# A change to a kernel

A Trainium2 kernel in raw Bass. Each change is traced through the code before it is run; then its result is given, and at the end why.

## The inputs

From the reference program:

~~~python
kernel_name = 'mk_lm_tower_d1_tok_ids256_r4_1c4cf9'
~~~

The reference program's inputs, by name, type and shape:

~~~text
x: int32 [8, 256]
L0_tok_byte_embed: float32 [64, 32]
L0_tok_channel_embed: float32 [4, 32]
L0_tok_start_token: float32 [32]
L0_tok_in_w: float32 [64, 32]
L0_tok_in_b: float32 [64]
L0_tok_conv_w: float32 [6, 64, 64, 3]
L0_tok_conv_b: float32 [6, 64]
L0_tok_pw_w: float32 [6, 64, 64]
L0_tok_pw_b: float32 [6, 64]
L0_tok_out1_w: float32 [64, 64]
L0_tok_out1_b: float32 [64]
L0_tok_out2_w: float32 [64, 64]
L0_tok_out2_b: float32 [64]
L0_attn_Q: float32 [8, 64, 64]
L0_attn_E: float32 [8, 64, 64]
L0_ffn_ln1_w: float32 [64]
L0_ffn_ln2_w: float32 [64]
L0_ffn_wq: float32 [64, 64]
L0_ffn_wk: float32 [32, 64]
L0_ffn_wv: float32 [32, 64]
L0_ffn_wo: float32 [64, 64]
L0_ffn_router_w: float32 [8, 64]
L0_ffn_w1: float32 [8, 170, 64]
L0_ffn_w2: float32 [8, 64, 170]
L0_ffn_w3: float32 [8, 170, 64]
~~~

## The kernel

This version passes the check below. Parts that the changes do not touch are left out, as marked.

~~~python
import concourse.bass as bass
from concourse import mybir
from contextlib import ExitStack
import numpy as np
B, T, C, V, EMB = 8, 256, 64, 64, 32
LAYERS, TAPS, PAD = 6, 3, 64
HEADS = 8
NH, NKV, HD = 4, 2, 16
NE, HID, MAIN = 8, 170, 128
REM = HID - MAIN
PAIRS, TILES, P = 4, 16, 128
CH = NE + NE // 2
NEG = -1e30
ATT_SCALE, FFN_SCALE = 64.0, 16.0
def tower(nc, x, tcn_w, tcn_b, out2_b, emb, in_b, attn_q, attn_e, qkv_w, wo_t, ln1, ln2, router,
          w1m, w1r, w3m, w3r, w2m, w2r, cos_t, sin_t, out):
    f32, f16, bf16, i32 = mybir.dt.float32, mybir.dt.float16, mybir.dt.bfloat16, mybir.dt.int32
    ALU = mybir.AluOpType
    ACT = mybir.ActivationFunctionType
    AX = mybir.AxisListType.X
    NBLK = 3 * LAYERS + LAYERS + 2
    ctx = ExitStack()
    with ctx:
        def sb(name, shape, dt=f32):
            return ctx.enter_context(nc.sbuf_tensor(name, shape, dt))
        def sem(name):
            return ctx.enter_context(nc.semaphore(name))
        bank = [ctx.enter_context(nc.psum_tensor(f"bank{i}", [P, 512], f32)) for i in range(8)]
        NW, NX = NBLK * P, 4 * (PAD + T)
# ... lines 30 to 54 left out
        L = sb("L", [P, TILES, V])
# ... lines 56 to 79 left out
        NWO = NH * C + NH
# ... lines 81 to 100 left out
        rw = sb("rw", [P, NE])
        rwh = sb("rwh", [P, 2, NE], f16)
        w1s = sb("w1s", [P, CH, P])
        w1h = sb("w1h", [P, 2, CH, P], f16)
        w3h = sb("w3h", [P, 2, CH, P], f16)
        w2s = sb("w2s", [P, NE, C])
        w2x = sb("w2x", [P, NE // 2, P])
        x2 = idx[:, :, :].rearrange("p a b -> p (a b)").bitcast(f32).rearrange("p (g c) -> p g c", c=C)
        fTs = onehot[:, :, :].rearrange("p a b -> p (a b)").bitcast(f16).rearrange("p (g c) -> p g c", c=P)
        lg = sb("lg", [P, 2, 4, NE])
        ge = sqr[:, 0, :, :].rearrange("p a (i j) -> p a i j", j=NE)
        gt = sqr[:, 1, :, :].rearrange("p a (i j) -> p a i j", j=NE)
        lowidx = sb("lowidx", [P, NE, NE])
        gate = sb("gate", [P, TILES, NE])
        sil = qT[:, :, 3, :]
        moe = qst[:, :, :, :, :, :].rearrange("p a b c d e -> p (a b c d e)")[:, 0:2 * 2 * NE * C].bitcast(f32) \
            .rearrange("p (a e c) -> p a e c", a=2, e=NE)
        fin = L
        names = ["ld_tok", "ld_emb", "ld_tcn0", "ld_tcn1", "ld_attn", "ld_ffn", "ld_w1", "ld_w3", "ld_w2", "stored",
# ... lines 120 to 123 left out
                 "M_ps", "M_ready", "q_ps", "q_ready", "om_ps", "om_ready", "o_ps", "o_ready", "e_ps", "h2_ready",
                 "var2_ready", "rstd2_ready", "q1_ready", "rinv_ready", "hr_ready", "hsplit_ready", "trh_ps", "hTs_ready",
                 "qkv_ps", "rope_ready", "v_ready", "split_ready", "stk_ps", "stk_ready", "p1_ps", "max_ready",
                 "nms_ready", "nmT_ps", "nmT_ready", "p2_ps", "exp2_ready", "y_ps", "y_ready", "yT_ps", "yT_ready",
                 "wo_ps", "x2_ready", "ym_ready", "ss_ready", "r2_ready", "fs_ready", "fsplit_ready", "trf_ps", "fTs_ready",
                 "rt_ps", "rexp_in", "rexp_ready", "gate_ready", "a_ps", "b_ps", "sil_ready", "hh_ready", "w2_ps",
                 "mix_ready", "fin_ready", "wts_ready", "w1cast", "hx_ready", "last_ready", "wt_zero_low", "wt_zero_high"]
        S = {n: sem(n) for n in names}
        QKV_BANK = (5, 5, 2, 0)
        STACK_B = {0: (6, 7), 2: (8, 9), 3: (10, 11), 4: (12, 13), 5: (14, 15)}
        def stack_bank(g):
            return g % 2 if g < 6 else 1
        block = ctx.enter_context(nc.Block())
        def xrows(half):
            return x[4 * half:4 * half + 4, 0:T - 1]
        @block.sync
        def _(sp):
            for half in range(2):
                sp.dma_start(idx[64 * half:64 * half + 64, :, 1:T],
# ... lines 143 to 177 left out
            for n, (wm, wr, s) in enumerate(((w1m, w1r, "ld_w1"), (w3m, w3r, "ld_w3"))):
                if n:
                    sp.wait_ge(S["w1cast"], 1)
                for half in range(2):
                    q = slice(64 * half, 64 * half + 64)
                    sp.dma_start(w1s[q, 0:NE, :], wm[:, :, :]).then_inc(S[s], 16)
                    sp.dma_start(w1s[q, NE:CH, :].rearrange("c k (two r) -> c (k two) r", two=2)[:, :, 0:REM],
                                 wr[:, :, :]).then_inc(S[s], 16)
# ... lines 186 to 195 left out
        def _(pool):
            n = [0]
            def link(ins):
                n[0] += 1
                ins.then_inc(S["gchain"], 1)
                pool.wait_ge(S["gchain"], n[0])
            made = [0]
            def const(ins):
                made[0] += 1
                ins.then_inc(S["consts"], 1)
                pool.wait_ge(S["consts"], made[0])
# ... lines 207 to 212 left out
            nc.gpsimd.memset(w2x[:, :, :], 0.0).then_inc(S["memz"], 1)
            nc.gpsimd.memset(w1s[:, NE:CH, :], 0.0).then_inc(S["memz"], 1)
            pool.wait_ge(S["memz"], 2)
            link(nc.gpsimd.memset(wo_sb[:, :], 0.0))
# ... lines 217 to 248 left out
            def split(dst, src, ready):
                link(nc.gpsimd.tensor_copy(dst[:, :, 0, :], src))
                nc.gpsimd.tensor_tensor(dst[:, :, 1, :], src, dst[:, :, 0, :], ALU.subtract).then_inc(S[ready], 1)
            def inverse_root(dst, src, p, before, ready):
                g4 = slice(4 * p, 4 * p + 4)
                pool.wait_ge(S[before], p + 1)
                nc.gpsimd.tensor_tensor(stat[:, dst, g4], stat[:, src, g4], neghalf[:, 0:4], ALU.pow) \
                    .then_inc(S[ready], 1)
            def variance_root(p):
                inverse_root(4, 3, p, "var_ready", "rstd_ready")
            def first_split(p):
                pool.wait_ge(S["s_ready"], p + 1)
                if p >= 2:
                    pool.wait_ge(S["tr16_ps"], p - 1)
                split(shl[:, p % 2], s2[:, p % 2, :, 0, :], "shl_ready")
            def first_h(p):
                g4 = slice(4 * p, 4 * p + 4)
                pool.wait_ge(S["ln_ready"], 1)
                nc.gpsimd.tensor_tensor(h[:, g4, :], L[:, g4, :], stat[:, 1, g4].unsqueeze(2)
                                        .to_broadcast([P, 4, V]), ALU.subtract).then_inc(S["h_ready"], 1)
            def variance2_root(p):
                inverse_root(12, 11, p, "var2_ready", "rstd2_ready")
            def square2_root(p):
                inverse_root(6, 5, p, "q1_ready", "rinv_ready")
            def second_split(p):
                pool.wait_ge(S["hr_ready"], p + 1)
                if p:
                    pool.wait_ge(S["trh_ps"], p)
                split(shlB[:, :, :, :], hrB[:, :, :], "hsplit_ready")
            def third_root(p):
                inverse_root(8, 7, p, "ss_ready", "r2_ready")
            def third_split(p):
                pool.wait_ge(S["fs_ready"], p + 1)
                if p >= 2:
                    pool.wait_ge(S["trf_ps"], p - 1)
                split(shl[:, p % 2], s2[:, p % 2, :, 0, :], "fsplit_ready")
            def head_sum(b):
                pool.wait_ge(S["ym_ready"], 2 * b + 2)
                m = ym[:, b % 2, :, :, :]
                link(nc.gpsimd.tensor_tensor(m[:, :, 0:2, :], m[:, :, 0:2, :], m[:, :, 2:4, :], ALU.add))
                link(nc.gpsimd.tensor_tensor(m[:, :, 0, :], m[:, :, 0, :], m[:, :, 1, :], ALU.add))
                nc.gpsimd.tensor_tensor(x2[:, 2 * b:2 * b + 2, :], m[:, :, 0, :], xf[:, 2 * b:2 * b + 2, :],
                                        ALU.add).then_inc(S["x2_ready"], 1)
                pool.wait_ge(S["x2_ready"], b + 1)
# ... lines 293 to 301 left out
                    if p:
                        variance2_root(p - 1)
                if s == 2 and p:
                    square2_root(p - 1)
                if s == 3:
                    if p:
                        second_split(p - 1)
                    if p + 2 < PAIRS:
                        variance_root(p + 2)
            variance2_root(PAIRS - 1)
            square2_root(PAIRS - 1)
            second_split(PAIRS - 1)
            for b in range(1, B + 1):
                if b in (5, 6):
                    third_split(b - 5)
                head_sum(b - 1)
                if b in (4, 5, 7):
                    third_root((b - 3) // 2)
            third_split(2)
            third_root(PAIRS - 1)
            third_split(PAIRS - 1)
            for p in range(PAIRS):
                g4 = slice(4 * p, 4 * p + 4)
                nc.gpsimd.tensor_tensor(hx[:, g4, :], h[:, g4, :], x2[:, g4, :], ALU.add).then_inc(S["hx_ready"], 1)
                pool.wait_ge(S["hx_ready"], p + 1)
            for g in range(TILES - 4):
                pool.wait_ge(S["mix_ready"], g + 1)
                m = moe[:, g % 2, :, :]
# ... lines 330 to 334 left out
        def _(act):
            def conv_gelu(l, gm):
                act.wait_ge(S["conv_ps"], 2 * l + gm + 1)
                if l:
                    act.wait_ge(S["pw_ps"], 2 * (l - 1) + gm + 1)
                nc.scalar.activation(hid1[:, gm, :], bank[gm][:, :], ACT.Gelu,
                                     bias=bt[:, l:l + 1]).then_inc(S["hid_ready"], 1)
            def pw_gelu(l, gm):
                act.wait_ge(S["pw_ps"], 2 * l + gm + 1)
                if l:
                    act.wait_ge(S["x_ready"], 2 + 2 * (l - 1) + gm + 1)
                nc.scalar.activation(hid2[:, gm, :], bank[2 + gm][:, :], ACT.Gelu,
                                     bias=bt[:, LAYERS + l:LAYERS + l + 1]).then_inc(S["pw_gelu"], 1)
# ... lines 348 to 357 left out
            def exponentials(p):
                act.wait_ge(S["lsub_ready"], p + 1)
                if p >= 2:
                    act.wait_ge(S["lsum_ready"], p - 1)
                nc.scalar.activation(ex[:, p % 2, :, :], L[:, 4 * p:4 * p + 4, :], ACT.Exp) \
                    .then_inc(S["exp_ready"], 1)
# ... lines 364 to 373 left out
            def turned_rows(p):
                act.wait_ge(S["tr32_ps"], p + 1)
                for hf in range(2):
                    q = slice(64 * hf, 64 * hf + 64)
                    r = nc.scalar.copy(bdT[q, 8 * p:8 * p + 8, q], bank[0][q, :].rearrange("p (a u) -> p a u", u=64))
                r.then_inc(S["bdT_ready"], 1)
                act.wait_ge(S["tr16_ps"], p + 1)
                nc.scalar.copy(sTs[:, 4 * p:4 * p + 4, :].rearrange("p a b -> p (a b)"),
                               bank[1][:, 0:256].bitcast(f16)).then_inc(S["sTs_ready"], 1)
            def outer_out(p):
                act.wait_ge(S["M_ps"], p + 1)
                for hf in range(2):
                    q = slice(64 * hf, 64 * hf + 64)
                    r = nc.scalar.copy(bdM[q, 2 * p:2 * p + 2, :, q],
                                       bank[1][q, 0:384].rearrange("p (b k j) -> p b k j", b=2, k=3))
                r.then_inc(S["M_ready"], 1)
            def q_out(p, a):
                act.wait_ge(S["q_ps"], 4 * p + a + 1)
                if p >= 2:
                    act.wait_ge(S["o_ps"], 4 * (p - 1))
                nc.scalar.mul(qT[:, p % 2, a, :], bank[2 + a % 2][:, :], 1.0 / ATT_SCALE).then_inc(S["q_ready"], 1)
            def o_out(g):
                act.wait_ge(S["o_ps"], g + 1)
                if g >= 2:
                    act.wait_ge(S["e_ps"], g - 1)
                nc.scalar.copy(oT[:, g % 2, :, :].rearrange("p a (cc t) -> p cc a t", cc=2),
                               bank[6][:, :].rearrange("p (cc a t) -> p cc a t", cc=2, a=4)) \
                    .then_inc(S["o_ready"], 1)
            def h_rows(p):
                act.wait_ge(S["trh_ps"], p + 1)
                nc.scalar.copy(hTs[:, 4 * p:4 * p + 4, :].rearrange("p a b -> p (a b)"),
                               bank[QKV_BANK[p]][:, 0:256].bitcast(f16)).then_inc(S["hTs_ready"], 1)
            def stacked(g):
                act.wait_ge(S["stk_ps"], g + 1)
                nc.scalar.copy(qkT[:, g, :, :].rearrange("p a b -> p (a b)"),
                               bank[stack_bank(g)][0:96, 0:384].bitcast(bf16)).then_inc(S["stk_ready"], 1)
# ... lines 410 to 434 left out
            def probs(b, u):
                act.wait_ge(S["p2_ps"], 3 * b + u + 1)
                if b >= 2:
                    act.wait_ge(S["y_ps"], b - 1)
                nc.scalar.activation(pT[:, b % 2, u, :], bank[5 + (3 * b + u) % 2][:, :],
                                     ACT.Exp).then_inc(S["exp2_ready"], 1)
            def y_rows(b):
                act.wait_ge(S["y_ps"], b + 1)
                if b >= 2:
                    act.wait_ge(S["wo_ps"], 2 * b - 2)
                nc.scalar.copy(yT[:, b % 2, :], bank[7][:, 0:T]).then_inc(S["yT_ready"], 1)
            def f_rows(p, b_):
                act.wait_ge(S["trf_ps"], p + 1)
                nc.scalar.copy(fTs[:, 4 * p:4 * p + 4, :].rearrange("p a b -> p (a b)"),
                               bank[b_][:, 0:256].bitcast(f16)).then_inc(S["fTs_ready"], 1)
            def router_exp(p):
                act.wait_ge(S["rexp_in"], p + 1)
                nc.scalar.activation(lg[:, p % 2, :, :], lg[:, p % 2, :, :], ACT.Exp).then_inc(S["rexp_ready"], 1)
            h_rows(2)
            stacked(4)
            stacked(5)
            for b in range(B + 1):
                if b >= 1:
                    y_rows(b - 1)
                if b in STACK_B:
                    stacked(STACK_B[b][0])
                if b in (6, 7):
                    f_rows(b - 6, 1)
                if b in (7, 8):
                    router_exp(b - 7)
                for u in range(3):
                    if u == 2 and b in STACK_B:
                        stacked(STACK_B[b][1])
                    if b < B:
                        probs(b, u)
                if b == 1:
                    h_rows(3)
            for n in range(PAIRS):
                for k in range(NE // 2):
                    for i in range(3):
                        u = CH * n + 3 * k + i
                        if (n, k, i) == (0, 0, 2):
                            f_rows(2, 6)
                        if (n, k, i) == (1, 1, 1):
                            f_rows(3, 4)
                        if (n, k, i) == (2, 1, 2):
                            router_exp(2)
# ... lines 482 to 488 left out
        def _(dve):
            n = [0]
            def link(ins):
                n[0] += 1
                ins.then_inc(S["vchain"], 1)
                dve.wait_ge(S["vchain"], n[0])
            V_ = nc.vector
# ... lines 496 to 521 left out
            def residual(l, gm):
                dve.wait_ge(S["pw_gelu"], 2 * l + gm + 1)
                dve.wait_ge(S["conv_ps"], 2 * l + gm + 1)
                V_.tensor_tensor(Xp[:, 2 * gm:2 * gm + 2, PAD:PAD + T], Xp[:, 2 * gm:2 * gm + 2, PAD:PAD + T],
                                 hid2[:, gm, :].rearrange("p (b t) -> p b t", b=2), ALU.add) \
                    .then_inc(S["x_ready"], 1)
            def split16(hi, lo, src, scale, scratch):
                link(V_.tensor_scalar(scratch, src, scale, None, ALU.mult))
                link(V_.tensor_copy(hi, scratch))
                link(V_.tensor_tensor(lo, scratch, hi, ALU.subtract))
            def weights_setup(stage):
# ... lines 533 to 542 left out
                elif stage in (2, 3):
                    dve.wait_ge(S["ld_w1" if stage == 2 else "ld_w3"], 64)
                    dst = w1h if stage == 2 else w3h
                    link(V_.tensor_scalar(w1s[:, :, :], w1s[:, :, :], lns[:, 1:2], FFN_SCALE, ALU.mult, ALU.mult))
# ... lines 547 to 555 left out
            def bc4(ap):
                return ap.unsqueeze(2).to_broadcast([P, 4, V])
            def logits_out(p):
                g4 = slice(4 * p, 4 * p + 4)
                dve.wait_ge(S["logits_ps"], p + 1)
                (V_.tensor_tensor(L[:, g4, :].rearrange("p (hf tt) v -> p tt hf v", hf=2),
                                      bank[4 + p][:, 0:256].rearrange("p (tt hf v) -> p tt hf v", tt=2, hf=2),
                                      b2bc[:, :].unsqueeze(1).unsqueeze(1).to_broadcast([P, 2, 2, V]), ALU.add)
                 .then_inc(S["logits_read"], 1))
            def ln0_a(p):
                g4 = slice(4 * p, 4 * p + 4)
                dve.wait_ge(S["logits_read"], p + 1)
                link(V_.tensor_reduce(stat[:, 2, g4], L[:, g4, :], AX, ALU.max))
                V_.tensor_tensor(L[:, g4, :], L[:, g4, :], bc4(stat[:, 2, g4]), ALU.subtract) \
                    .then_inc(S["lsub_ready"], 1)
                dve.wait_ge(S["lsub_ready"], p + 1)
            def centre(p, src, c_, q_, at, ready):
                g4 = slice(4 * p, 4 * p + 4)
                link(V_.tensor_reduce(stat[:, 2, g4], src, AX, ALU.add))
                link(V_.scalar_tensor_tensor(c_, bc4(stat[:, 2, g4]), -1.0 / V, src, ALU.mult, ALU.add))
                link(V_.tensor_tensor(q_, c_, c_, ALU.mult))
                link(V_.tensor_reduce(stat[:, 9, g4], q_, AX, ALU.add))
                V_.tensor_scalar(stat[:, at, g4], stat[:, 9, g4], 1.0 / V, 1e-5, ALU.mult, ALU.add) \
                    .then_inc(S[ready], 1)
            def ln0_b(p):
                centre(p, L[:, 4 * p:4 * p + 4, :], cen[:, p % 2], sqr[:, p % 2], 3, "var_ready")
            def exp_sum(p):
                dve.wait_ge(S["exp_ready"], p + 1)
                V_.tensor_reduce(stat[:, 0, 4 * p:4 * p + 4], ex[:, p % 2, :, :], AX, ALU.add) \
                    .then_inc(S["lsum_ready"], 1)
# ... lines 586 to 595 left out
            def mask_omega(g):
                dve.wait_ge(S["om_ps"], g + 1)
                if g >= 2:
                    dve.wait_ge(S["o_ps"], g - 1)
                V_.tensor_tensor(om[:, g % 2, :].rearrange("p (a t) -> p a t", t=64),
                                 bank[4][:, :].rearrange("p (a t) -> p a t", t=64),
                                 trimul[:, :].unsqueeze(1).to_broadcast([P, 8, 64]), ALU.mult) \
                    .then_inc(S["om_ready"], 1)
            def ln2_a(p):
                g4 = slice(4 * p, 4 * p + 4)
                dve.wait_ge(S["e_ps"], 4 * p + 4)
                dve.wait_ge(S["h_ready"], p + 1)
                V_.tensor_tensor(h[:, g4, :], h[:, g4, :], bank[7][:, 0:256].rearrange("p (a c) -> p a c", a=4),
                                 ALU.add).then_inc(S["h2_ready"], 1)
                dve.wait_ge(S["h2_ready"], p + 1)
            def ln2_b(p):
                if p:
                    dve.wait_ge(S["hr_ready"], p)
                centre(p, h[:, 4 * p:4 * p + 4, :], cenB[:, :, :], sqrB[:, :, :], 11, "var2_ready")
            def ln2_c(p):
                g4 = slice(4 * p, 4 * p + 4)
                dve.wait_ge(S["rstd2_ready"], p + 1)
                link(V_.tensor_tensor(xf[:, g4, :], cenB[:, :, :], bc4(stat[:, 12, g4]), ALU.mult))
                link(V_.tensor_tensor(stat[:, 10, g4], stat[:, 12, g4], stat[:, 12, g4], ALU.mult))
                link(V_.tensor_tensor(stat[:, 10, g4], stat[:, 10, g4], stat[:, 9, g4], ALU.mult))
                V_.tensor_scalar(stat[:, 5, g4], stat[:, 10, g4], 1.0 / V, 1e-6, ALU.mult, ALU.add) \
                    .then_inc(S["q1_ready"], 1)
            def ln2_d(p):
                g4 = slice(4 * p, 4 * p + 4)
                dve.wait_ge(S["rinv_ready"], p + 1)
                if p:
                    dve.wait_ge(S["hsplit_ready"], p)
                V_.tensor_tensor(hrB[:, :, :], xf[:, g4, :], bc4(stat[:, 6, g4]), ALU.mult) \
                    .then_inc(S["hr_ready"], 1)
            def rotary(p):
                dve.wait_ge(S["qkv_ps"], p + 1)
                src = bank[QKV_BANK[p]][:, :].rearrange("p (a c) -> p a c", a=4)
                qk = src[:, :, 0:96]
                link(V_.tensor_tensor(rope[:, :, :], qk, cos4[:, :, :], ALU.mult))
                for d in range(2):
                    def half(ap, k):
                        return ap.rearrange("p a (n two e) -> p a n two e", two=2, e=8)[:, :, :, k, :]
                    link(V_.tensor_tensor(half(rot[:, :, :], d), half(qk, 1 - d), half(sin4[:, :, :], d), ALU.mult))
                dve.wait_ge(S["consts"], 13)
                V_.tensor_scalar(vaug[:, 4 * p:4 * p + 4, :, 0:HD],
                                 src[:, :, 96:128].rearrange("p a (n e) -> p a n e", e=HD), 1.0 / FFN_SCALE, None,
                                 ALU.mult).then_inc(S["v_ready"], 1)
                link(V_.tensor_tensor(rope[:, :, :], rope[:, :, :], rot[:, :, :], ALU.add))
            def exact_parts(p):
                if p >= 2:
                    dve.wait_ge(S["stk_ps"], 4 * (p - 1))
                r6 = rope[:, :, :].rearrange("p a (n e) -> p a n e", e=HD)
                t6 = rot[:, :, :].rearrange("p a (n e) -> p a n e", e=HD)
                d_ = qst[:, p % 2, :, :, :, :]
                link(V_.tensor_copy(d_[:, :, :, 0, :], r6))
                link(V_.tensor_tensor(t6, r6, d_[:, :, :, 0, :], ALU.subtract))
                link(V_.tensor_copy(d_[:, :, 0:4, 3, :], t6[:, :, 0:4, :]))
                link(V_.tensor_copy(d_[:, :, 4:6, 1, :], t6[:, :, 4:6, :]))
                V_.tensor_tensor(d_[:, :, 0:4, 5, :], t6[:, :, 0:4, :], d_[:, :, 0:4, 3, :], ALU.subtract)
                V_.tensor_tensor(d_[:, :, 4:6, 2, :], t6[:, :, 4:6, :], d_[:, :, 4:6, 1, :], ALU.subtract)
                V_.tensor_copy(d_[:, :, 0:4, 1, :], d_[:, :, 0:4, 0, :])
                V_.tensor_copy(d_[:, :, 0:4, 2, :], d_[:, :, 0:4, 0, :])
                V_.tensor_copy(d_[:, :, 0:4, 4, :], d_[:, :, 0:4, 3, :])
                V_.tensor_copy(d_[:, :, 4:6, 3, :], d_[:, :, 4:6, 0, :])
                V_.tensor_copy(d_[:, :, 4:6, 5, :], d_[:, :, 4:6, 0, :])
                V_.tensor_copy(d_[:, :, 4:6, 4, :], d_[:, :, 4:6, 1, :]).then_inc(S["split_ready"], 1)
                dve.wait_ge(S["split_ready"], p + 1)
# ... lines 663 to 698 left out
            def row_max(b):
                for u in range(3):
                    dve.wait_ge(S["p1_ps"], 3 * b + u + 1)
                    g, h0, nh = (2 * b, 0, 4) if u == 0 else (2 * b + 1, 2 * (u - 1), 2)
                    V_.tensor_reduce(nmx[:, g, h0:h0 + nh],
                                     bank[3 + (3 * b + u) % 2][:, :].rearrange("p (n s) -> p n s", n=nh),
                                     AX, ALU.max, negate=True).then_inc(S["max_ready"], 1)
                dve.wait_ge(S["max_ready"], 3 * b + 3)
                src, d_, r_ = nmx[:, 2 * b:2 * b + 2, :], nms[:, b % 2, :, :, :], nmr[:, b % 2, :, :]
                if b >= 2:
                    dve.wait_ge(S["nmT_ps"], b - 1)
                link(V_.tensor_copy(d_[:, :, :, 0], src))
                link(V_.tensor_tensor(r_, src, d_[:, :, :, 0], ALU.subtract))
                link(V_.tensor_copy(d_[:, :, :, 1], r_))
                V_.tensor_tensor(d_[:, :, :, 2], r_, d_[:, :, :, 1], ALU.subtract).then_inc(S["nms_ready"], 1)
            def max_out(b):
                dve.wait_ge(S["nmT_ps"], b + 1)
                if b >= 2:
                    dve.wait_ge(S["p2_ps"], 3 * b - 3)
                V_.tensor_copy(nmT[:, b % 2, :, :].rearrange("p a b -> p (a b)"),
                               bank[0][0:3 * NH, 0:P].bitcast(bf16)).then_inc(S["nmT_ready"], 1)
            def share(g):
                b = g // 2
                dve.wait_ge(S["wo_ps"], g + 1)
                if b >= 2:
                    dve.wait_ge(S["x2_ready"], b - 1)
                link(V_.reciprocal(rec[:, g, :], bank[2][:, NH * C:NWO]))
                V_.tensor_tensor(ym[:, b % 2, g % 2, :, :], bank[2][:, 0:NH * C].rearrange("p (n c) -> p n c", n=NH),
                                 rec[:, g, :].unsqueeze(2).to_broadcast([P, NH, C]), ALU.mult) \
                    .then_inc(S["ym_ready"], 1)
            def rms_square(p):
                g4 = slice(4 * p, 4 * p + 4)
                dve.wait_ge(S["x2_ready"], 2 * p + 2)
                link(V_.tensor_tensor(sqr[:, p % 2, :, :], x2[:, g4, :], x2[:, g4, :], ALU.mult))
                link(V_.tensor_reduce(stat[:, 10, g4], sqr[:, p % 2, :, :], AX, ALU.add))
                V_.tensor_scalar(stat[:, 7, g4], stat[:, 10, g4], 1.0 / C, 1e-6, ALU.mult, ALU.add) \
                    .then_inc(S["ss_ready"], 1)
            def rms_rows(p):
                g4 = slice(4 * p, 4 * p + 4)
                dve.wait_ge(S["r2_ready"], p + 1)
                if p >= 2:
                    dve.wait_ge(S["fsplit_ready"], p - 1)
                V_.tensor_tensor(s2[:, p % 2, :, 0, :], x2[:, g4, :], bc4(stat[:, 8, g4]), ALU.mult) \
                    .then_inc(S["fs_ready"], 1)
            def b8(ap):
                return ap.unsqueeze(2).to_broadcast([P, 4, NE])
            def router_in(p):
                g4 = slice(4 * p, 4 * p + 4)
                dve.wait_ge(S["rt_ps"], p + 1)
                l_ = lg[:, p % 2, :, :]
                ps = bank[(1, 1, 7, 4)[p]][:, 0:4 * NE].rearrange("p (a e) -> p a e", a=4)
                link(V_.tensor_reduce(stat[:, 10, g4], ps, AX, ALU.max))
                link(V_.tensor_tensor(l_, ps, b8(stat[:, 10, g4]), ALU.subtract))
                V_.tensor_scalar(l_, l_, 1.0 / FFN_SCALE, None, ALU.mult).then_inc(S["rexp_in"], 1)
            def gates(p):
                g4 = slice(4 * p, 4 * p + 4)
                dve.wait_ge(S["rexp_ready"], p + 1)
                l_ = lg[:, p % 2, :, :]
                e_i = l_.unsqueeze(3).to_broadcast([P, 4, NE, NE])
                e_j = l_.unsqueeze(2).to_broadcast([P, 4, NE, NE])
                low = lowidx[:, :, :].unsqueeze(1).to_broadcast([P, 4, NE, NE])
                link(V_.tensor_tensor(gt[:, :, :, :], e_j, e_i, ALU.is_gt))
                link(V_.tensor_tensor(ge[:, :, :, :], e_j, e_i, ALU.is_ge))
                link(V_.tensor_tensor(ge[:, :, :, :], ge[:, :, :, :], low, ALU.mult))
                link(V_.tensor_tensor(ge[:, :, :, :], ge[:, :, :, :], gt[:, :, :, :], ALU.max))
                link(V_.tensor_reduce(gate[:, g4, :], ge[:, :, :, :], AX, ALU.add))
                link(V_.scalar_tensor_tensor(gate[:, g4, :], gate[:, g4, :], 1.5, l_, ALU.is_lt, ALU.mult))
                link(V_.tensor_reduce(stat[:, 10, g4], l_, AX, ALU.add))
                link(V_.tensor_reduce(stat[:, 9, g4], gate[:, g4, :], AX, ALU.add))
                link(V_.scalar_tensor_tensor(stat[:, 9, g4], stat[:, 10, g4], 1e-9, stat[:, 9, g4], ALU.mult, ALU.add))
                link(V_.reciprocal(stat[:, 10, g4], stat[:, 9, g4]))
                V_.tensor_tensor(gate[:, g4, :], gate[:, g4, :], b8(stat[:, 10, g4]), ALU.mult) \
                    .then_inc(S["gate_ready"], 1)
                dve.wait_ge(S["gate_ready"], p + 1)
            row_max(0)
            max_out(0)
            for b in range(B + 1):
                if b + 1 < B:
                    row_max(b + 1)
                if b == 0:
                    ln2_a(3)
                    ln2_b(3)
                    rotary(2)
                if b == 1:
                    ln2_d(3)
                    exact_parts(2)
                if b == 3:
                    rotary(3)
                if b in (5, 6):
                    rms_rows(b - 5)
                if b in (7, 8):
                    router_in(b - 7)
                if b >= 1:
                    share(2 * b - 2)
                if b + 1 < B:
                    max_out(b + 1)
                if b == 0:
                    ln2_c(3)
                if b == 3:
                    exact_parts(3)
                if b >= 1:
                    share(2 * b - 1)
                if b in (4, 5, 7):
                    rms_square((b - 3) // 2)
                if b == 7:
                    gates(0)
            rms_rows(2)
            def mix(g):
                dve.wait_ge(S["w2_ps"], 16 * (g // 4) + 12 + g % 4 + 1)
                if 2 <= g < TILES - 2:
                    dve.wait_ge(S["fin_ready"], g - 1)
                V_.tensor_tensor(moe[:, g % 2, :, :], bank[4 + g % 4][:, :].rearrange("p (e c) -> p e c", e=NE),
                                 gate[:, g, :].unsqueeze(2).to_broadcast([P, NE, C]), ALU.mult) \
                    .then_inc(S["mix_ready"], 1)
            def reduce_rows(g):
                dve.wait_ge(S["mix_ready"], g + 1)
                dve.wait_ge(S["hx_ready"], PAIRS)
                link(V_.tensor_reduce(fin[:, g, :], moe[:, g % 2, :, :].rearrange("p e c -> p c e"), AX, ALU.add))
                V_.tensor_tensor(fin[:, g, :], fin[:, g, :], hx[:, g, :], ALU.add).then_inc(S["last_ready"], 1)
            for n_ in range(PAIRS):
                for k in range(NE // 2):
                    for i in range(3):
# ... lines 821 to 826 left out
                                                sil[:, u % 2, :], ALU.mult, ALU.mult).then_inc(S["hh_ready"], 1)
                        if n_ and 3 * k + i in (1, 2, 3, 4):
                            mix(4 * (n_ - 1) + 3 * k + i - 1)
                        if (n_, k, i) == (0, 1, 0):
                            router_in(2)
                        if (n_, k, i) == (0, 0, 2):
                            rms_square(3)
                        if (n_, k, i) == (0, 2, 0):
                            rms_rows(3)
                        if (n_, k, i) == (0, 3, 0):
                            gates(1)
                        if (n_, k, i) == (2, 0, 2):
                            router_in(3)
                        if (n_, k, i) in ((2, 2, 0), (2, 3, 0)):
                            gates(k)
            for g in range(TILES - 4, TILES):
                mix(g)
                reduce_rows(g)
        @block.tensor
        def _(pe):
            def mm(out_, l_, r_, a, z, skip=False):
                return nc.tensor.matmul(out_, l_, r_, start=a, stop=z, skip_group_check=skip)
            pe.wait_ge(S["embc_ready"], 1)
# ... lines 850 to 920 left out
            def queries(p):
                if p == 0:
                    pe.wait_ge(S["wts_ready"], 1)
                    pe.wait_ge(S["pw_gelu"], 2 * LAYERS)
                for a in range(4):
                    if 4 * p + a >= 2:
                        pe.wait_ge(S["q_ready"], 4 * p + a - 1)
                    rhs = sTs[:, 4 * p:4 * p + 4, :].rearrange("p a b -> p (a b)")
                    for w in range(2):
                        r = mm(bank[2 + a % 2][:, :], qwh[:, w, a, :], rhs, w == 0, w == 1)
                    r.then_inc(S["q_ps"], 1)
            def omega(g):
                p = g // 4
                pe.wait_ge(S["q_ready"], 4 * p + 4)
                pe.wait_ge(S["bdT_ready"], p + 1)
                if g == 0:
                    pe.wait_ge(S["logits_read"], 1)
                if g >= 1:
                    pe.wait_ge(S["om_ready"], g)
# ... lines 940 to 944 left out
            def attend(g):
# ... lines 946 to 949 left out
                if g == 0:
                    pe.wait_ge(S["logits_read"], 3)
                if g >= 1:
                    pe.wait_ge(S["o_ready"], g)
# ... lines 954 to 962 left out
            def project(g):
                pe.wait_ge(S["o_ready"], g + 1)
                if g == 0:
                    pe.wait_ge(S["logits_read"], 4)
                if g % 4 == 0 and g:
                    pe.wait_ge(S["h2_ready"], g // 4)
                for a in range(4):
                    r = mm(bank[7][:, 64 * (g % 4):64 * (g % 4) + 64], oT[:, g % 2, a, :], ew[:, a, :],
                           a == 0, a == 3)
                r.then_inc(S["e_ps"], 1)
            def rows(p):
                pe.wait_ge(S["hsplit_ready"], p + 1)
                before = (("logits_read", 2), ("v_ready", 1), ("q_ready", TILES), ("nmT_ready", 3))[p]
                pe.wait_ge(S[before[0]], before[1])
                b_ = bank[QKV_BANK[p]]
                for a in range(4):
                    r = nc.tensor.transpose(b_[:, 64 * a:64 * a + 64].bitcast(f16),
                                            shlB[:, a, :, :].rearrange("p a b -> p (a b)"), ident16[:, :])
                r.then_inc(S["trh_ps"], 1)
            def qkv(p):
                pe.wait_ge(S["hTs_ready"], p + 1)
                if p == 0:
                    pe.wait_ge(S["w1cast"], 1)
                if p == PAIRS - 1:
                    pe.wait_ge(S["nmT_ready"], 4)
                for a in range(4):
                    for w in range(2):
                        r = mm(bank[QKV_BANK[p]][:, P * a:P * a + P], hTs[:, 4 * p + a, :], qkvh[:, w, :], w == 0, w == 1)
                r.then_inc(S["qkv_ps"], 1)
            def stack(g):
                p = g // 4
                pe.wait_ge(S["split_ready"], p + 1)
                if g < 2:
                    pe.wait_ge(S[("bdT_ready", "M_ready")[g]], PAIRS)
                else:
                    pe.wait_ge(S["stk_ready"], g - 1 if g < 6 else g)
                for n_ in range(6):
                    r = nc.tensor.transpose(bank[stack_bank(g)][0:96, 64 * n_:64 * n_ + 64].bitcast(bf16),
                                            qst[:, p % 2, g % 4, n_, :, :].rearrange("p a b -> p (a b)"),
                                            identb[:, :])
                r.then_inc(S["stk_ps"], 1)
            def scores_for_max(b, u):
                pe.wait_ge(S["stk_ready"], 2 * b + (1 if u == 0 else 2))
                U = 3 * b + u
                if U == 0:
                    pe.wait_ge(S["consts"], 14)
                    pe.wait_ge(S["q_ready"], TILES)
                if U == 1:
                    pe.wait_ge(S["om_ready"], TILES)
                if U >= 2:
                    pe.wait_ge(S["max_ready"], U - 1)
                o = bank[3 + U % 2]
                if u == 0:
                    mm(o[:, :], identb[:, :], mask_t[:, :, :].rearrange("p a b -> p (a b)"), True, False)
                    for n_ in range(NH):
                        r = mm(o[:, P * n_:P * n_ + P], qkT[:, 2 * b, n_, :], qkT[:, 2 * b, NH + n_ // 2, :],
                               False, n_ == NH - 1)
                else:
                    for i in range(2):
                        n_ = 2 * (u - 1) + i
                        mm(o[:, T * i:T * i + T].rearrange("p (a s) -> p a s", a=2),
                           qkT[:, 2 * b + 1, n_, :], qkT[:, 2 * b:2 * b + 2, NH + n_ // 2, :], True, False)
                        r = mm(o[:, T * i + P:T * i + T], identb[:, :], mask_t[:, 0, :], False, True)
                r.then_inc(S["p1_ps"], 1)
            def max_rows(b):
                pe.wait_ge(S["nms_ready"], b + 1)
                if b:
                    pe.wait_ge(S["nmT_ready"], b)
                if b == 0:
                    pe.wait_ge(S["stk_ready"], 5)
                if b == 3:
                    pe.wait_ge(S["hTs_ready"], PAIRS)
                if b == 4:
                    pe.wait_ge(S["v_ready"], PAIRS)
                for a in range(2):
                    r = nc.tensor.transpose(bank[0][0:3 * NH, 64 * a:64 * a + 64].bitcast(bf16),
                                            nms[:, b % 2, a, :, :].rearrange("p a b -> p (a b)"), identb[:, :])
                r.then_inc(S["nmT_ps"], 1)
            def scores_shifted(b, u):
                pe.wait_ge(S["nmT_ready"], b + 1)
                U = 3 * b + u
                if U == 0:
                    pe.wait_ge(S["v_ready"], 2)
                if U == 1:
                    pe.wait_ge(S["o_ready"], TILES)
                if U >= 2:
                    pe.wait_ge(S["exp2_ready"], U - 1)
                o = bank[5 + U % 2]
                if u < 2:
                    for i in range(2):
                        n_ = 2 * u + i
                        ov_ = o[:, T * i:T * i + T].rearrange("p (a s) -> p a s", a=2)
                        mm(ov_, qkT[:, 2 * b, NH + n_ // 2, :], qkT[:, 2 * b:2 * b + 2, n_, :], True, False)
                        mm(ov_, selh[:, n_, :], nmT[:, b % 2, :, :], False, False)
                        r = mm(o[:, T * i:T * i + P], identb[:, :], mask_s[:, 0, :], False, True)
                else:
                    mm(o[:, :], identb[:, :], mask_s[:, :, :].rearrange("p a b -> p (a b)"), True, False)
                    for n_ in range(NH):
                        ov_ = o[:, P * n_:P * n_ + P]
                        mm(ov_, selh[:, n_, :], nmT[:, b % 2, 1, :], False, False)
                        r = mm(ov_, qkT[:, 2 * b + 1, NH + n_ // 2, :], qkT[:, 2 * b + 1, n_, :],
                               False, n_ == NH - 1)
                r.then_inc(S["p2_ps"], 1)
            def values(b):
                pe.wait_ge(S["exp2_ready"], 3 * b + 3)
                pe.wait_ge(S["v_ready"], b // 2 + 1)
                if b == 0:
                    pe.wait_ge(S["h2_ready"], PAIRS)
                else:
                    pe.wait_ge(S["yT_ready"], b)
                for n_ in range(NH):
                    o = bank[7][32 * n_:32 * n_ + 32, 0:T]
                    c0 = T * (n_ % 2)
                    mm(o, vaug[:, 2 * b, n_ // 2, :], pT[:, b % 2, n_ // 2, c0:c0 + T], True, False)
                    r = mm(bank[7][32 * n_:32 * n_ + 32, P:T], vaug[:, 2 * b + 1, n_ // 2, :],
                           pT[:, b % 2, 2, P * n_:P * n_ + P], False, True)
                r.then_inc(S["y_ps"], 1)
            def out_rows(b, a):
                pe.wait_ge(S["yT_ready"], b + 1)
                g = 2 * b + a
                if g:
                    pe.wait_ge(S["ym_ready"], g)
                else:
                    pe.wait_ge(S["v_ready"], 3)
                    pe.wait_ge(S["ld_ffn"], 16 * 16)
                mm(bank[2][:, 0:NWO], yT[:, b % 2, P * a:P * a + P], wo_sb[:, :], True, True) \
                    .then_inc(S["wo_ps"], 1)
            def f_transposed(p, b_):
                pe.wait_ge(S["fsplit_ready"], p + 1)
                if p == 0:
                    pe.wait_ge(S["stk_ready"], TILES)
                elif p == 1:
                    pe.wait_ge(S["rexp_in"], 1)
                elif p == 2:
                    pe.wait_ge(S["exp2_ready"], 3 * B)
                else:
                    pe.wait_ge(S["mix_ready"], 1)
                for a in range(4):
                    r = nc.tensor.transpose(bank[b_][:, 64 * a:64 * a + 64].bitcast(f16),
                                            shl[:, p % 2, a, :, :].rearrange("p a b -> p (a b)"), ident16[:, :])
                r.then_inc(S["trf_ps"], 1)
            def routed(p, b_):
                pe.wait_ge(S["fTs_ready"], p + 1)
                if p == 2:
                    pe.wait_ge(S["yT_ready"], B)
                if p == 3:
                    pe.wait_ge(S["mix_ready"], 5)
                for a in range(4):
                    for w in range(2):
                        r = mm(bank[b_][:, NE * a:NE * a + NE], fTs[:, 4 * p + a, :], rwh[:, w, :], w == 0, w == 1)
                r.then_inc(S["rt_ps"], 1)
# ... lines 1114 to 1136 left out
            project(TILES - 1)
            scores_for_max(0, 0)
            scores_for_max(0, 1)
            rows(2)
            stack(4)
            scores_for_max(0, 2)
            stack(5)
            qkv(2)
            max_rows(0)
            for b in range(B + 1):
                if b + 1 < B:
                    scores_for_max(b + 1, 0)
                    scores_for_max(b + 1, 1)
                if b >= 1:
                    values(b - 1)
                if b + 1 < B:
                    scores_for_max(b + 1, 2)
                if b in STACK_B:
                    stack(STACK_B[b][0])
                if b in (6, 7):
                    f_transposed(b - 6, 1)
                if b < B:
                    scores_shifted(b, 0)
                if b >= 1:
                    out_rows(b - 1, 0)
                if b < B:
                    scores_shifted(b, 1)
                if b in (6, 7):
                    routed(b - 6, 1)
                if b + 1 < B:
                    max_rows(b + 1)
                if b in STACK_B:
                    stack(STACK_B[b][1])
                if b < B:
                    scores_shifted(b, 2)
                if b >= 1:
                    out_rows(b - 1, 1)
                if b == 1:
                    rows(3)
                if b == 2:
                    qkv(3)
            def down(n_, k, t_):
                v = 4 * n_ + k
                pe.wait_ge(S["hh_ready"], 3 * (v + 1))
                if v == 0:
                    pe.wait_ge(S["ld_w2"], 48)
                if v == 0 and t_ >= 2:
                    pe.wait_ge(S["fTs_ready"] if t_ == 2 else S["rexp_in"], 3)
                if n_ and k == 0:
                    pe.wait_ge(S["mix_ready"], 4 * (n_ - 1) + t_ + 1)
                if t_ == 0 and n_ in (1, 2) and k == 0:
                    pe.wait_ge(S["fTs_ready"] if n_ == 1 else S["rexp_in"], PAIRS)
                o = bank[4 + t_]
                c = slice(P * t_, P * t_ + P)
                mm(o[:, P * k:P * k + P], hh[:, v % 2, 2, c], w2x[:, k, :], True, False)
                for i in range(2):
                    e = 2 * k + i
                    r = mm(o[:, C * e:C * e + C], hh[:, v % 2, i, c], w2s[:, e, :], False, i == 1)
                r.then_inc(S["w2_ps"], 1)
            for n_ in range(PAIRS):
                rhs = fTs[:, 4 * n_:4 * n_ + 4, :].rearrange("p a b -> p (a b)")
                pe.wait_ge(S["fTs_ready"], n_ + 1)
                for k in range(NE // 2):
                    for i in range(3):
# ... lines 1201 to 1203 left out
                        for w_, b0, read, done in ((w1h, 0, "sil_ready", "a_ps"), (w3h, 2, "hh_ready", "b_ps")):
                            if u == 0:
                                pe.wait_ge(S["nmT_ready" if b0 == 0 else "ym_ready"], B if b0 == 0 else TILES)
                                pe.wait_ge(S["w1cast"], 2)
                            if u == 1:
                                pe.wait_ge(S["rexp_in" if b0 == 0 else "max_ready"], 2 if b0 == 0 else 3 * B)
                            if u >= 2:
                                pe.wait_ge(S[read], u - 1)
# ... lines 1212 to 1227 left out
def kernel(**inputs):
# ... lines 1229 to 1234 left out
    def cat(*xs):
        return _np.concatenate(xs, axis=1)
# ... lines 1237 to 1247 left out
    cos_t = (_np.tile(_np.cos(ang), (1, NH + NKV)) * scale).astype(_np.float32)
    sin_t = (_np.tile(_np.sin(ang) * sign, (1, NH + NKV)) * scale).astype(_np.float32)
# ... lines 1250 to 1264 left out
    for name, v in arrs.items():
        v = _np.ascontiguousarray(v)
        arrays[f"in_{name}_dram"] = v
        args.append(nc.dram_tensor(f"in_{name}_dram", v.shape, _mybir.dt.from_np(v.dtype), kind="ExternalInput").ap())
    args.append(nc.dram_tensor("out_0_dram", (B, T, C), _mybir.dt.float32, kind="ExternalOutput").ap())
# ... lines 1270 to 1273 left out
~~~

## The check

Each version is built for the chip and then run in the instruction-level simulator with its race detector on. The run must end, and the outputs must be finite and agree with the reference within bounds. A version can fail by a data race, a semaphore race, a deadlock, NaN or inf, wrong values, a read of memory that it has not written, or a refusal by the build. The simulator fills memory that was never written with NaN and refuses most reads of bytes that still belong to an earlier tile.

## Change 1, to the kernel above

~~~diff
--- before.py
+++ after.py
@@ -130,7 +130,7 @@
                  "mix_ready", "fin_ready", "wts_ready", "w1cast", "hx_ready", "last_ready", "wt_zero_low", "wt_zero_high"]
         S = {n: sem(n) for n in names}
         QKV_BANK = (5, 5, 2, 0)
-        STACK_B = {0: (6, 7), 2: (8, 9), 3: (10, 11), 4: (12, 13), 5: (14, 15)}
+        STACK_B = {0: (6, 7), 2: (8, 9), 3: (10, 11), 5: (14, 15)}
         def stack_bank(g):
             return g % 2 if g < 6 else 1
         block = ctx.enter_context(nc.Block())
@@ -308,16 +308,17 @@
                         second_split(p - 1)
                     if p + 2 < PAIRS:
                         variance_root(p + 2)
-            variance2_root(PAIRS - 1)
-            square2_root(PAIRS - 1)
-            second_split(PAIRS - 1)
             for b in range(1, B + 1):
-                if b in (5, 6):
-                    third_split(b - 5)
+                if b == 2:
+                    variance2_root(3)
+                    square2_root(3)
+                if b == 3:
+                    second_split(3)
+                if b in (5, 6, 8):
+                    third_split((b - 4) // 2 if b > 5 else 0)
+                if b in (3, 5, 7):
+                    third_root((b - 3) // 2)
                 head_sum(b - 1)
-                if b in (4, 5, 7):
-                    third_root((b - 3) // 2)
-            third_split(2)
             third_root(PAIRS - 1)
             third_split(PAIRS - 1)
             for p in range(PAIRS):
@@ -456,6 +457,8 @@
             for b in range(B + 1):
                 if b >= 1:
                     y_rows(b - 1)
+                if b == 5:
+                    stacked(13)
                 if b in STACK_B:
                     stacked(STACK_B[b][0])
                 if b in (6, 7):
@@ -467,8 +470,10 @@
                         stacked(STACK_B[b][1])
                     if b < B:
                         probs(b, u)
-                if b == 1:
+                if b == 3:
                     h_rows(3)
+                if b == 4:
+                    stacked(12)
             for n in range(PAIRS):
                 for k in range(NE // 2):
                     for i in range(3):
@@ -776,33 +781,32 @@
                 if b + 1 < B:
                     row_max(b + 1)
                 if b == 0:
+                    rotary(2)
+                if b == 2:
                     ln2_a(3)
                     ln2_b(3)
-                    rotary(2)
-                if b == 1:
+                if b == 3:
                     ln2_d(3)
-                    exact_parts(2)
-                if b == 3:
+                if b == 4:
                     rotary(3)
-                if b in (5, 6):
-                    rms_rows(b - 5)
+                if b in (5, 6, 8):
+                    rms_rows((b - 4) // 2 if b > 5 else 0)
                 if b in (7, 8):
                     router_in(b - 7)
                 if b >= 1:
                     share(2 * b - 2)
                 if b + 1 < B:
                     max_out(b + 1)
-                if b == 0:
+                if b == 1:
+                    exact_parts(2)
+                if b == 2:
                     ln2_c(3)
-                if b == 3:
+                if b == 4:
                     exact_parts(3)
+                if b in (3, 5, 7):
+                    rms_square((b - 3) // 2)
                 if b >= 1:
                     share(2 * b - 1)
-                if b in (4, 5, 7):
-                    rms_square((b - 3) // 2)
-                if b == 7:
-                    gates(0)
-            rms_rows(2)
             def mix(g):
                 dve.wait_ge(S["w2_ps"], 16 * (g // 4) + 12 + g % 4 + 1)
                 if 2 <= g < TILES - 2:
@@ -833,8 +837,8 @@
                             rms_square(3)
                         if (n_, k, i) == (0, 2, 0):
                             rms_rows(3)
-                        if (n_, k, i) == (0, 3, 0):
-                            gates(1)
+                        if (n_, k, i) in ((0, 2, 1), (1, 2, 0)):
+                            gates(n_)
                         if (n_, k, i) == (2, 0, 2):
                             router_in(3)
                         if (n_, k, i) in ((2, 2, 0), (2, 3, 0)):
@@ -972,7 +976,7 @@
                 r.then_inc(S["e_ps"], 1)
             def rows(p):
                 pe.wait_ge(S["hsplit_ready"], p + 1)
-                before = (("logits_read", 2), ("v_ready", 1), ("q_ready", TILES), ("nmT_ready", 3))[p]
+                before = (("logits_read", 2), ("v_ready", 1), ("q_ready", TILES), ("nmT_ready", 5))[p]
                 pe.wait_ge(S[before[0]], before[1])
                 b_ = bank[QKV_BANK[p]]
                 for a in range(4):
@@ -983,8 +987,6 @@
                 pe.wait_ge(S["hTs_ready"], p + 1)
                 if p == 0:
                     pe.wait_ge(S["w1cast"], 1)
-                if p == PAIRS - 1:
-                    pe.wait_ge(S["nmT_ready"], 4)
                 for a in range(4):
                     for w in range(2):
                         r = mm(bank[QKV_BANK[p]][:, P * a:P * a + P], hTs[:, 4 * p + a, :], qkvh[:, w, :], w == 0, w == 1)
@@ -1030,9 +1032,7 @@
                     pe.wait_ge(S["nmT_ready"], b)
                 if b == 0:
                     pe.wait_ge(S["stk_ready"], 5)
-                if b == 3:
-                    pe.wait_ge(S["hTs_ready"], PAIRS)
-                if b == 4:
+                if b == 5:
                     pe.wait_ge(S["v_ready"], PAIRS)
                 for a in range(2):
                     r = nc.tensor.transpose(bank[0][0:3 * NH, 64 * a:64 * a + 64].bitcast(bf16),
@@ -1146,6 +1146,8 @@
             for b in range(B + 1):
                 if b + 1 < B:
                     scores_for_max(b + 1, 0)
+                    if b == 5:
+                        stack(13)
                     scores_for_max(b + 1, 1)
                 if b >= 1:
                     values(b - 1)
@@ -1153,6 +1155,8 @@
                     scores_for_max(b + 1, 2)
                 if b in STACK_B:
                     stack(STACK_B[b][0])
+                if b == 4:
+                    qkv(3)
                 if b in (6, 7):
                     f_transposed(b - 6, 1)
                 if b < B:
@@ -1171,10 +1175,10 @@
                     scores_shifted(b, 2)
                 if b >= 1:
                     out_rows(b - 1, 1)
-                if b == 1:
+                if b == 3:
                     rows(3)
-                if b == 2:
-                    qkv(3)
+                if b == 4:
+                    stack(12)
             def down(n_, k, t_):
                 v = 4 * n_ + k
                 pe.wait_ge(S["hh_ready"], 3 * (v + 1))
~~~

### Trace

**Step 1. Hunks in order.**
- `STACK_B` loses key 4 (`12, 13`).
- Pool loop: `variance2_root(3)` and `square2_root(3)` move from before the loop to b == 2, `second_split(3)` to b == 3. `third_split` runs at b 5, 6, 8 and `third_root` at 3, 5, 7, ahead of `head_sum`.
- ACT: `stacked(13)` at b == 5 after `y_rows`, `h_rows(3)` at the end of b == 3, `stacked(12)` at the end of b == 4 (bank 1, `stk_ready`).
- DVE: `ln2_a(3)`, `ln2_b(3)`, `ln2_c(3)` move from b == 0 to b == 2, and `ln2_d(3)` from 1 to 3. `rotary(3)` and `exact_parts(3)` move to b == 4. `exact_parts(2)` goes after `max_out`. The `rms_*` calls are re-timed and `gates(0)` leaves the loop.
- DVE FFN loop: `gates(0)` at (0,2,1), `gates(1)` at (1,2,0).
- PE: `rows(3)` waits for `nmT_ready` 5 (bank 0). `qkv(3)` loses its wait. `max_rows` keeps only the `v_ready` wait, at b == 5. `stack(13)`, `qkv(3)`, `rows(3)` and `stack(12)` move.

**Step 2. Pool loop against its producers.** `third_root(0)` at b = 3 waits for `ss_ready` 1, from `rms_square(0)` in DVE's b = 3. That waits for `x2_ready` 2, from `head_sum(0)` and `head_sum(1)`, which Pool issues at b = 1 and 2. `third_root(1)` at b = 5 needs `x2_ready` 4, from `head_sum(3)` at Pool's b = 4. `third_split(2)` at b = 8 needs `fs_ready` 3, from `rms_rows(2)` at DVE's b = 8, with (8 - 4) // 2 = 2. `second_split(3)` at b = 3 needs `hr_ready` 4, from `ln2_d(3)`, which DVE issues before `share(4)`, so `head_sum(2)` is not needed first. No cycle among these calls by themselves.

**Step 3. Bank 0 and `rows(3)`.** Bank 0 carries `max_rows`' output and pair 3's h transposes and qkv. At the end of PE's b = 3, `max_rows(4)` has already been issued. `rows(3)` waits for `nmT_ready` 5, so `max_out(4)` has read the bank. `qkv(3)` in b = 4 waits for `hTs_ready` 4, so `h_rows(3)` has read it. `max_rows(5)` later in b = 4 waits for `v_ready` 4. In `rotary`, the three reads of q and k are linked before the `v_ready` instruction, so that count covers all reads. The removed waits are replaced; this closes.

**Step 4. Is `ln2_a(3)` at b == 2 still early enough?** Its increment is `.then_inc(S["h2_ready"], 1)`, one per pair, so the fourth increment is `ln2_a(3)`. A consumer is in `values`: `if b == 0: pe.wait_ge(S["h2_ready"], PAIRS)`, with PAIRS = 4. The wait protects bank 7, where `project` left E output and `values(0)` writes. No hunk touches it.

PE's first trip, b = 0, issues scores for batch 1, `stack(6)`, shifted scores for batch 0, `max_rows(1)`, `stack(7)`. `values` needs b >= 1, so nothing there waits for count 4. In b = 1, PE issues `scores_for_max(2, 0)` and `(2, 1)`, then `values(0)`: it stops for `h2_ready` 4.

DVE in b = 0 issues `row_max(1)`, `rotary(2)`, `max_out(1)`. In b = 1 it starts `row_max(2)`, whose loop takes u = 0, 1, 2. For u = 2 it needs `p1_ps` 3·2 + 2 + 1 = 9, from `scores_for_max(2, 2)`. PE issues that after `values(b - 1)` in the same trip, so DVE stops inside `row_max(2)` with `p1_ps` at 8.

Only after `row_max(2)`, then `share(0)`, `max_out(2)`, `exact_parts(2)` and `share(1)`, does DVE reach b = 2 and, after `row_max(3)`, `ln2_a(3)`. So PE waits for DVE's `ln2_a(3)`, and DVE waits for a matmul that PE has queued behind `values(0)`.

**Step 5. Can any other increment break it?** `h2_ready` is raised in `ln2_a` alone among the printed lines. DVE's earlier calls, in the left-out part, can be for pairs 0 to 2; the only printed call is for pair 3. `ln2_c(3)`, `ln2_d(3)` and Pool's `variance2_root(3)` were all moved later together with `ln2_a(3)`, which fits it being the only pair-3 call. The Trainium skill's TensorE page states that MATMULs start and complete in program order, with only weight loads pulled ahead, so `scores_for_max(2, 2)` cannot pass `values(0)`. The VectorE queue is strict FIFO by the PSUM page. Even if `row_max(2)` finished, `share(0)` needs `wo_ps` 1, from `out_rows(0, 0)`, which needs `yT_ready` 1, from `y_rows(0)`, which needs `y_ps` 1 from the same `values(0)`. The cycle closes twice, on every schedule.

**Step 6. `stack(13)` and `scores_for_max(6, 1)`.** In PE's b = 5 the order is `scores_for_max(6, 0)`, `stack(13)`, `scores_for_max(6, 1)`, `values(4)`. The third waits for `stk_ready` 2·6 + 2 = 14, which is `stacked(13)`. ACT in b = 5 first issues `y_rows(4)`, waiting for `y_ps` 5, from `values(4)`. Before that ACT has done stacks 0 to 12, count 13. That is a second cycle, reached later than the first.

**Step 7. `gates(0)` moved behind `router_in(2)`.** `router_in(2)` at (0,1,0) writes `lg[:, 0]`, since 2 % 2 = 0. `gates(0)` at (0,2,1) reads `lg[:, 0]` after waiting only for `rexp_ready` 1. It would read pair 2's shifted, unexponentiated logits, so the gates of pair 0 would be wrong. This lies beyond both stops.

**Step 8. Anything earlier that would be reported first?** In the trips reached, DVE's b = 0 only drops the ln2 calls and keeps `rotary(2)`. `qkv(2)` is issued before the PE loop, and `rope`/`rot` of pair 1 were consumed by `exact_parts(1)` in DVE order, with linked instructions. Pool reaches `head_sum(0)` and waits for `ym_ready` 2. No added access lands on an unordered buffer before the stop, and operands and shapes are unchanged, so no build rule is newly touched.

**Step 9. Weighing.** The fault met first is the cycle at b = 1: `values(0)` waits for the fourth `h2_ready`, while DVE's `ln2_a(3)` stands behind `row_max(2)` and `share(0)`, which need PE work after `values(0)`. It does not depend on timing. The second cycle at b = 5 and the overwritten `lg` would follow. The forecast is that the run never ends: a deadlock.

Verdict before the run: it deadlocks (chance of passing: 2 in 100).

### Result

The version deadlocked.

~~~text
DeadlockException: Deadlock detected!
simulate(): machine quiescent with 47 timeline(s) still parked — deadlock:
  core 0 I-1386: parked on SemWait { wait: SyncWait { sync_type: semaphore, id: 166, ant_name: Some("p1_ps"), wait_mode: sem_ge_imm, wait_value: Some(9), wait_reg: None }, receive_overhead_ns: 7 }
  core 0 I-256: parked on SemWait { wait: SyncWait { sync_type: semaphore, id: 179, ant_name: Some("ym_ready"), wait_mode: sem_ge_imm, wait_value: Some(2), wait_reg: None }, receive_overhead_ns: 35 }
  core 0 I-2780: parked on SemWait { wait: SyncWait { sync_type: semaphore, id: 151, ant_name: Some("h2_ready"), wait_mode: sem_ge_imm, wait_value: Some(4), wait_reg: None }, receive_overhead_ns: 29 }
[cut]
~~~

## Trying a fix

Step 4 names the fault shown: core 0 parks on `p1_ps` 9 in `row_max(2)`, `h2_ready` 4 in `values(0)` and `ym_ready` 2 in `head_sum(0)`; the message is cut. Only `ln2_a(3)` must return to b == 0. Steps 6 and 7 name two later faults, mended too.

~~~diff
--- before.py
+++ after.py
@@ -456,8 +456,8 @@
             stacked(5)
             for b in range(B + 1):
+                if b == 5:
+                    stacked(13)
                 if b >= 1:
                     y_rows(b - 1)
-                if b == 5:
-                    stacked(13)
                 if b in STACK_B:
                     stacked(STACK_B[b][0])
@@ -782,7 +782,7 @@
                     row_max(b + 1)
                 if b == 0:
+                    ln2_a(3)
                     rotary(2)
                 if b == 2:
-                    ln2_a(3)
                     ln2_b(3)
                 if b == 3:
@@ -838,5 +838,5 @@
                         if (n_, k, i) == (0, 2, 0):
                             rms_rows(3)
-                        if (n_, k, i) in ((0, 2, 1), (1, 2, 0)):
+                        if (n_, k, i) in ((0, 0, 2), (1, 2, 0)):
                             gates(n_)
                         if (n_, k, i) == (2, 0, 2):
~~~

`ln2_a(3)` at b == 0 needs only `project(15)`, so `values(0)` proceeds. `stacked(13)` ahead of `y_rows(4)` needs only `stack(13)`, issued before `values(4)`. `gates(0)` at (0, 0, 2) reads `lg[:, 0]` before `router_in(2)` overwrites it, and follows `rms_square(3)`, whose use of `sqr` is linked. The counts close in every printed trip. The risk left is a buffer shared through left-out lines, such as `cenB` or `sqrB`, in the later ln2 steps; a pass is likely. Chance of passing: 85 in 100.

The patched version passed the check.

The run confirms that the three hunks together pass; the patched version was not run on a chip. The second hunk, which moves `ln2_a(3)`, removes the cycle shown. Given up are the later place of `ln2_a(3)`, the place of `stacked(13)` behind `y_rows(4)` and, by five turns of the innermost FFN loop, the place of `gates(0)`. No run tested any hunk alone, so the need for the first and third hunks rests on steps 6 and 7. "needs only `project(15)`" is false: `ln2_a` also waits for `h_ready` 4. Nor must the call be in b == 0: ahead of `row_max(2)` in b == 1 would do.

## Why change 1 failed

The rule comes from the code: `values` for b == 0 executes `pe.wait_ge(S["h2_ready"], PAIRS)`. Before the change `ln2_a(3)` stood in b == 0, ahead of everything in DVE's queue that needs work behind `values(0)`.

A chip would hang too: the waits are in the program, MATMULs start in program order (TensorE page), and VectorE is strict FIFO (PSUM page). Not run on a chip.

The trace in hindsight. The forecast was right, by the true cause. Step 4 decided it, and the second closing of the cycle in step 5 holds as well.

Step 1 is inexact twice: "`max_rows` keeps only the `v_ready` wait", while it also keeps `nms_ready`, `nmT_ready` and, at b == 0, `stk_ready` 5; and "`qkv(3)` loses its wait", while it keeps `hTs_ready` 4.

Step 5's pairs 0 to 2 and step 8's `exact_parts(1)` rest on left-out lines; the parked wait for `h2_ready` 4 supports the former. Step 8's "with linked instructions" is also not wholly true: in `exact_parts` the last two subtractions that read `rot` are not linked, and only the wait for `split_ready` follows them.

Steps 6 and 7 are sound by the printed lines, but no run showed either fault: the first run stopped before both, and the patched version mends both.

To carry over. When a producer call is moved to a later trip of one in-order queue, find every wait for its count on the other queues, and check that no wait which the producer's queue must pass first depends, directly or through another queue, on work issued behind such a wait.
